# A change to a kernel

A Trainium2 kernel in Tile. Each change is traced through the code before it is run; then its result is given, and at the end why.

## The inputs

From the reference program:

~~~python
kernel_name = 'mk_decoder_preln_d1_seqx_r4_24f6f0'
~~~

The reference program's inputs, by name, type and shape:

~~~text
x: float32 [2, 1024, 256]
ctx_1024: float32 [2, 77, 256]
L0_attn_qkv_w: float32 [256, 768]
L0_attn_qkv_b: float32 [768]
L0_attn_out_w: float32 [256, 256]
L0_attn_out_b: float32 [256]
L0_attn_g_attn: float32 [256]
L0_attn_b_attn: float32 [256]
L0_attn_g1: float32 [256]
L0_attn_b1: float32 [256]
L0_attn_g2: float32 [256]
L0_attn_b2: float32 [256]
L0_attn_w_ctx: float32 [256, 256]
L0_attn_w_x: float32 [256, 256]
L0_attn_b_inl: float32 [256]
L0_attn_ff_w1: float32 [256, 1024]
L0_attn_ff_b1: float32 [1024]
L0_attn_ff_w2: float32 [1024, 256]
L0_attn_ff_b2: float32 [256]
L0_xattn_Wq: float32 [256, 256]
L0_xattn_bq: float32 [256]
L0_xattn_Wk: float32 [256, 256]
L0_xattn_bk: float32 [256]
L0_xattn_Wv: float32 [256, 256]
L0_xattn_bv: float32 [256]
L0_xattn_Wo: float32 [256, 256]
L0_xattn_bo: float32 [256]
L0_ffn_W_in: float32 [2040, 256]
L0_ffn_b_in: float32 [2040]
L0_ffn_W_out: float32 [256, 2040]
~~~

## The kernel

This version passes the check below. Parts that the changes do not touch are left out, as marked.

~~~python
from contextlib import ExitStack
import numpy as np
import concourse.bass as bass
import concourse.tile as tile
from concourse import mybir
from concourse._compat import with_exitstack
from concourse.masks import make_causal_mask, make_identity
F32 = mybir.dt.float32
BF16 = mybir.dt.bfloat16
AF = mybir.ActivationFunctionType
ALU = mybir.AluOpType
AX = mybir.AxisListType
P = 128
B, S, D = 2, 1024, 256
T = 77
H, HD = 16, 16
SLOT = 32
NG = 4
TB = 512
NTB = B * S // TB
BPB = S // TB
NQ = TB // P
DC = D // P
VROW = H * (HD + 1) + SLOT - HD - 1
FF = 1024
NITER, DT = 8, 0.1
EPS = 1e-5
PAR, NODES, INNER, LEAVES = 8, 255, 127, 128
NFP = FF // P // 2
WS = 2 * P * DC
NEG = -1.0e30
SCALE = 0.25
_COLS = {}
# ... lines 34 to 41 left out
NCOLS = _n
_INS = {
    "xtok": (P, NTB * NQ * D), "vecs": (P, NCOLS), "wq": (P, DC * D), "wk": (P, DC * D),
    "wv": (P, DC * D), "vrows": (1, 5 * D), "wo": (P, DC * D), "woT": (P, DC * D),
    "w_ctx": (P, DC * D), "w_x": (P, DC * D), "ff1": (P, NFP * WS), "ff2": (P, NFP * WS),
# ... lines 47 to 49 left out
FULL, ROWS, COLUMNS = (P, P), (SLOT, P), (P, SLOT)
class Op:
    def __init__(self, engine, cost, delay, out, ins, issue, table=None):
        self.engine, self.cost, self.delay, self.issue = engine, cost, delay, issue
        self.table = table
        self.out, self.ins = out, [ap for ap in ins if hasattr(ap, "free_size")]
class Heads:
    def __init__(self, banks, columns, one, read, engine, mask=None):
        self.banks, self.one, self.read, self.engine = banks, one, read, engine
        self.mask, self.steps = mask, len(columns)
        self.mode = FULL if mask else ROWS
        self.span = sum(max(n, P) for n in columns) / 600
        self.left = [0, 2] if engine == "dve" else [2, 0]
        self.reads = []
class Clock:
    HANDOVER = 0.06
    MARGIN = 0.7
    TURNS = {FULL: 0.2, ROWS: 0.215, COLUMNS: 0.135}
    ALONE, MIXED = 1.3, 0.5
    SETS = {AF.Gelu: "gelu", AF.Exp: "exp"}
    def __init__(self, nc):
        self.nc = nc
        self.pe = 0.0
        self.dma = 1.4
        self.at = {"act": 0.0, "dve": 0.0, "pool": 0.0, "dma": 0.8}
        self.written = {}
        self.used = {}
        self.banks = [0.0] * 8
        self.table = None
        self.mode = (P, P)
        self.each = 0.0
        self.children = []
    @staticmethod
    def pieces(ap):
        if not hasattr(ap, "ap"):
            ap = ap[:]
        dims = ap.ap
        starts, width = [ap.offset % (dims[0][0] or 1 << 30)], 0
        for step, n in dims[1:]:
            if step >= P:
                starts = [at + step * i for at in starts for i in range(n)]
            else:
                width += step * (n - 1)
        return {(ap.name, i) for at in starts for i in range(at // P, (at + width) // P + 1)}
    def ready(self, aps):
        return max((self.written.get(p, 0.0) for ap in aps for p in self.pieces(ap)), default=0.0)
    def note(self, at, out, ins):
        for p in self.pieces(out):
            self.written[p] = at
        for ap in (out, *ins):
            for p in self.pieces(ap):
                self.used[p] = max(self.used.get(p, 0.0), at)
    def run(self, op):
        end = self.when(op) + op.cost
        if op.table and op.table != self.table:
            self.table = op.table
            end += 1.3
        self.at[op.engine] = end
        self.note(end + op.delay, op.out, op.ins)
        op.issue()
    def when(self, op):
        before = max((self.used.get(p, 0.0) for p in self.pieces(op.out)), default=0.0)
        if op.engine == "dma":
            before = 0.0
        return max(self.at[op.engine], max(self.ready(op.ins), before) + self.HANDOVER)
    def matmul(self, out, w, x, **kw):
        mode = tuple(SLOT if ap.ap[0][1] == SLOT else P for ap in (w, out))
        n = out.free_size()
        one = max(n / 1200, 0.108) * 2 if x.dtype == F32 else max(n / 2400, 0.056)
        if mode == ROWS:
            one = self.each
        elif mode == COLUMNS:
            one /= 4
        self.array(one, mode, out, w, x)
        return self.nc.tensor.matmul(out, w, x, **kw)
    def evict(self, out, ps, scale=None, bias=None):
        if scale is None and bias is None:
            return [
                self.activation(out, ps, AF.Copy), self.vector("tensor_copy", out, ps)
            ]
        args = (bias, None, ALU.add) if scale is None else (scale, bias, ALU.mult, ALU.add)
        return [
            self.activation(out, ps, AF.Identity, bias=bias, scale=1.0 if scale is None else scale),
            self.vector("tensor_scalar", out, ps, *args),
        ]
    def transpose(self, out, x, ident):
        self.array(0.109, (P, P), out, x)
        return self.nc.tensor.transpose(out, x, ident)
    def array(self, cost, mode, out, *ins):
        cost += self.turn(mode)
        self.mode = mode
        self.pe = max(self.pe, self.ready(ins) + self.HANDOVER) + cost
        self.note(self.pe + 0.14, out, ins)
    def turn(self, mode):
        return self.TURNS[mode] if mode != self.mode else 0.0
    def activation(self, out, x, func, bias=0.0, scale=1.0):
        cost = 0.06 + x.free_size() * 0.00083 + (0.08 if hasattr(bias, "free_size") else 0.0)
        return Op(
            "act", cost, 0.1, out, (x, bias, scale),
            lambda: self.nc.scalar.activation(out, x, func, bias=bias, scale=scale),
            self.SETS.get(func),
        )
    def vector(self, name, out, *args, **kw):
        n = max([out.free_size()] + [a.free_size() for a in args if hasattr(a, "free_size")])
        cost = 0.06 + n * (0.00053 if out.dtype == BF16 else 0.00105)
        psum = any(hasattr(a, "name") and a.name.startswith("bank") for a in args)
        cost += 0.07 if psum and sum(hasattr(a, "free_size") for a in args) > 1 else 0.0
        return Op(
            "dve", cost, 0.085, out, args, lambda: getattr(self.nc.vector, name)(out, *args, **kw)
        )
    def pool(self, name, out, *args, **kw):
        cost = 0.15 + out.free_size() * (0.0009 if name == "affine_select" else 0.0021)
        cost += 0.82 if ALU.pow in args else 0.0
        def issue():
            if name == "affine_select":
                self.nc.gpsimd.affine_select(out=out, in_=args[0], **kw)
            else:
                getattr(self.nc.gpsimd, name)(out, *args, **kw)
        return Op("pool", cost, 0.06, out, args, issue)
    def fill(self, engine, out, value):
        cost = 0.06 + out.free_size() * (0.00083 if engine == "pool" else 0.0007)
        to = self.nc.gpsimd if engine == "pool" else self.nc.vector
        return Op(engine, cost, 0.08, out, (), lambda: to.memset(out, value))
    def move(self, out, src):
        return Op("dma", 0.63, 1.6, out, (src,), lambda: self.nc.sync.dma_start(out=out, in_=src))
    def load(self, out, src, after=None):
        if after is not None:
            self.at["dma"] = max(
                self.at["dma"], max(self.used.get(p, 0.0) for p in self.pieces(after))
            )
        self.at["dma"] += 0.47
        self.dma = max(self.dma, self.at["dma"]) + out.free_size() * 4 * P / 330e3
        self.note(self.dma + 2.0, out, ())
        self.nc.sync.dma_start(out=out, in_=src)
    def store(self, out, src):
        self.at["dma"] = max(self.at["dma"], self.ready((src,))) + 0.47
        self.dma = max(self.dma, self.at["dma"]) + src.free_size() * 4 * P / 330e3
        self.nc.sync.dma_start(out=out, in_=src)
    def free_banks(self):
        return sorted((at, i) for i, at in enumerate(self.banks))
    def take(self, tiles, n):
        got = [i for _, i in self.free_banks()[:n]]
        for i in got:
            self.banks[i] = float("inf")
        return [tiles[i] for i in got]
    def free(self, *tiles):
        for t in tiles:
            self.banks[int(t.name.split("_")[0][4:])] = (
                max(self.used.get(p, 0.0) for p in self.pieces(t)) + self.HANDOVER
            )
    def start(self, need):
        if isinstance(need, Op):
            return self.when(need)
        aps, kind = need[:2]
        if callable(kind):
            return self.pe if kind() else float("inf")
        at = max(self.pe, self.ready(aps) + self.HANDOVER)
        if kind:
            at = max(at, self.free_banks()[kind - 1][0])
        return at
    def choices(self, t, todo):
        need = t["need"]
        if isinstance(need, list):
            need = t["op"] = min(need, key=lambda op: self.when(op) + op.cost + op.delay)
        if isinstance(need, Op) or not isinstance(need[1], Heads):
            at = self.start(need)
            if isinstance(need, Op) or not need[0]:
                return [(at, 0.0, None)]
            worth = max(0.0, self.ready(need[0]) + self.MARGIN - at) + self.turn((need[2:] or [FULL])[0])
            return [(at, worth, None)]
        own = need[1]
        found = [(self.when(op), 0.0, None) for op, _ in own.reads[:1]]
        if not own.left:
            return found
        free = self.free_banks()
        ready = self.ready(need[0]) + self.HANDOVER
        two = max(self.pe, ready, free[3][0])
        one = max(self.pe, ready, free[1][0]) + self.ALONE
        found.append((one, self.turn(own.mode), [(own, own.left[0])]))
        if len(own.left) == 2:
            found.append((two, self.turn(own.mode), [(own, 0), (own, 2)]))
        for u in todo:
            other = None if isinstance(u["need"], (Op, list)) else u["need"][1]
            if not isinstance(other, Heads) or other.engine == own.engine:
                continue
            at = max(two, self.ready(u["need"][0]) + self.HANDOVER)
            for j0 in own.left:
                if 2 - j0 in other.left:
                    worth = self.turn(max(own.mode, other.mode)) - self.MIXED
                    worth += abs(own.span - other.span) / 2
                    found.append((at, worth, [(own, j0), (other, 2 - j0)]))
        return found
    def issue(self, heads):
        heads = [(unit, j0 + i) for unit, j0 in heads for i in range(2)]
        heads = [(unit, j, *unit.banks(1)) for unit, j in heads]
        for unit, j, ps in heads:
            if unit.mask:
                unit.mask(j, ps)
        self.each = max(unit.span for unit, _, _ in heads) / sum(unit.steps for unit, _, _ in heads)
        for step in range(max(unit.steps for unit, _, _ in heads)):
            for unit, j, ps in reversed(heads):
                if step < unit.steps:
                    unit.one(j, ps, step)
        for unit, j, ps in heads:
            reads = unit.read(j, ps)
            last = max(i for i, op in enumerate(reads) if any(ap.name == ps.name for ap in op.ins))
            unit.reads += [(op, ps if i == last else None) for i, op in enumerate(reads)]
            if j % 2:
                unit.left.remove(j - 1)
    def spawn(self, steps):
        self.children.append(steps)
    def beside(self, steps):
        over = []
        def run():
            yield from steps
            over.append(True)
        self.spawn(run())
        return lambda: bool(over)
    def weave(self, *threads):
        todo = [dict(done=[0.0], need=((), None), stages=list(t)) for t in threads]
        def place(t):
            begin, end, cost, _ = t["stages"][0]
            return begin + (end - begin) * t["done"][0] / cost
        def go_on(t):
            pe, stage = self.pe, t["stages"][0]
            try:
                t["need"] = next(t["stages"][0][3])
            except StopIteration:
                t["stages"].pop(0)
                t["done"], t["need"] = [0.0], ((), None)
                if not t["stages"]:
                    todo.remove(t)
            t["done"][0] += self.pe - pe
            for steps in self.children:
                child = (*stage[:3], steps)
                todo.append(dict(done=t["done"], need=((), None), stages=[child]))
            self.children = []
        while todo:
            best = None
            for t in todo:
                for at, worth, heads in self.choices(t, todo):
                    key = round(at + worth, 1), place(t)
                    if best is None or key < best[0]:
                        best = key, at, t, heads
            _, at, now, heads = best
            assert at < 1e6, "no stage can go on"
            need = now["need"]
            if heads:
                pe = self.pe = max(self.pe, at - self.ALONE if len(heads) == 1 else at)
                self.issue(heads)
                for t in todo:
                    if not isinstance(t["need"], (Op, list)):
                        share = sum(u is t["need"][1] for u, _ in heads) / len(heads)
                        t["done"][0] += share * (self.pe - pe)
            elif isinstance(need, (Op, list)):
                self.run(now["op"] if isinstance(need, list) else need)
                go_on(now)
            elif isinstance(need[1], Heads):
                op, ps = need[1].reads.pop(0)
                self.run(op)
                if ps is not None:
                    self.free(ps)
                if not need[1].reads and not need[1].left:
                    go_on(now)
            else:
                self.pe = max(self.pe, at)
                go_on(now)
@with_exitstack
def decoder_kernel(ctx: ExitStack, tc: tile.TileContext, ins: dict, out: bass.AP):
    nc = tc.nc
# ... lines 320 to 325 left out
    PSUM = bass.MemoryType.PSUM
    const = ctx.enter_context(tc.tile_pool(name="const", bufs=1))
    work = ctx.enter_context(tc.tile_pool(name="work", bufs=2))
    psum = ctx.enter_context(tc.tile_pool(name="psum", bufs=1, space=PSUM))
    clock = Clock(nc)
    psums = [psum.tile([P, TB], F32, tag=f"bank{i}", name=f"bank{i}") for i in range(8)]
    def banks(n):
        return clock.take(psums, n)
    def bank():
        return banks(1)[0]
    def atile(name, tag, bufs, shape=(P, DC, TB)):
        return work.tile(list(shape), F32, tag=tag, name=name, bufs=bufs)
    def dtile(name, shape=(P, DC, TB)):
        return work.tile(list(shape), F32, tag="d", name=name, bufs=6)
    def load(name, shape, pool=const, tag=None, **kw):
        t = pool.tile([P, *shape], F32, tag=tag or name, name=name + "_sb", **kw)
        flat = t if len(shape) == 1 else t.rearrange("p a b -> p (a b)")
        clock.load(flat, ins[name])
        return t
    def load_x(tb, tag, bufs=2):
        x = work.tile([P, NQ, D], F32, tag=tag, name=f"{tag}{tb}", bufs=bufs)
        at = tb * NQ * D
        clock.load(x.rearrange("p i d -> p (i d)"), ins["xtok"][:, at : at + NQ * D])
        return x
    class Stream:
        def __init__(self, name, n, each):
            self.name, self.n, self.each, self.tiles = name, n, each, []
        def more(self):
            i = len(self.tiles)
            if i < self.each * NTB:
                name = f"{self.name}{self.n}"
                t = work.tile([P, WS], F32, tag=f"w{name}", name=f"{name}_{i}", bufs=2)
                at = i % self.each * WS
                clock.load(t, ins[name][:, at : at + WS], self.tiles[i - 2] if i > 1 else None)
                self.tiles.append(t)
        def __getitem__(self, i):
            return self.tiles[i].rearrange("p (c f) -> p c f", c=DC)
# ... lines 363 to 370 left out
    vrow = const.tile([P, 4, D], F32, tag="vrow", name="vrow")
# ... lines 372 to 375 left out
    xrow = work.tile([P, D], F32, tag="raw", name="xrow", bufs=2)
# ... lines 377 to 382 left out
    def col(name, i):
        at = _COLS[name][0] + i
        return vecs[:, at : at + 1]
    ident = const.tile([P, P], F32, tag="ident", name="ident")
    make_identity(nc, ident)
    mask32 = work.tile([P, P], F32, name="mask32", tag="d", bufs=6)
    make_causal_mask(nc, mask32, NEG)
    mask, ident16 = (const.tile([P, P], BF16, tag=n, name=n) for n in ("mask", "ident16"))
    half = const.tile([P, NQ], F32, tag="half", name="half")
    nc.gpsimd.memset(half, -0.5)
    clock.at.update(pool=2.5, dve=1.0, act=1.0)
    paths = const.tile([P, 2, P], BF16, tag="paths16", name="paths16")
    w_dx = const.tile([P, DC, D], F32, tag="w_dx", name="w_dx")
    half_b = const.tile([P, 2 * PAR], F32, tag="half_b", name="half_b")
    nmax = [const.tile([P, NG, P], F32, tag=f"nmax{i}", name=f"nmax{i}") for i in range(3)]
    qT = [const.tile([P, NG, TB], F32, tag=f"qT{i}", name=f"qT{i}") for i in range(2)]
    xq = const.tile([P, NG, TB], F32, tag="xq", name="xq")
    kT = const.tile([P, NG, S], F32, tag="kT", name="kT")
    v = const.tile([P, S // P, VROW], F32, tag="v", name="v")
    w_ac = const.tile([P, DC, D], F32, tag="w_ac", name="w_ac")
    b_ac = const.tile([P, DC], F32, tag="b_ac", name="b_ac")
    xk = [const.tile([P, NG, T], F32, tag=f"xk{b}", name=f"xk{b}") for b in range(B)]
    xv = [const.tile([P, 1, VROW], F32, tag=f"xv{b}", name=f"xv{b}") for b in range(B)]
    def zeros(t):
        src = col("shift", 0).to_broadcast([P, t.free_size()])
        return clock.activation(t.rearrange("p g t -> p (g t)"), src, AF.Copy, scale=0.0)
    def ones(t):
        n = H * (HD + 1)
        heads = t[:, :, :n].rearrange("p c (h s) -> p c h s", s=HD + 1)
        return clock.fill("dve", heads[:, :, :, HD], 1.0), clock.fill("dve", t[:, :, n:], 1.0)
    def fill():
        for t in (qT[0], nmax[0], nmax[1]):
            yield clock.fill("dve", t, 0.0)
        yield clock.activation(
            kT.rearrange("p g t -> p (g t)"), col("shift", 0).to_broadcast([P, NG * S]), AF.Copy
        )
        yield clock.vector("tensor_copy", mask, mask32)
        yield clock.vector("tensor_copy", ident16, ident)
        for t in (v, *xv):
            yield from ones(t)
        spare.extend(nmax[:2])
        done.add("filled")
    def fill_late():
# ... lines 426 to 428 left out
        yield clock.activation(w_dx, w_x, AF.Copy, scale=DT * DT)
# ... lines 430 to 433 left out
        at = _COLS["b_in"][0]
        yield clock.vector("tensor_scalar", half_b, vecs[:, at : at + 2 * PAR], 0.5, None, ALU.mult)
        spare.extend(nmax[2:])
        done.add("filled late")
    def mm_cols(ps, w, src, cols, n=TB):
        for c in range(DC):
            clock.matmul(ps, w[:, c, cols], src[:, c, :n], start=c == 0, stop=c == DC - 1)
    def add_row(t, i):
        yield clock.vector("tensor_tensor", t, t, vrow[:, i : i + 1, :].to_broadcast([P, NQ, D]), ALU.add)
    def moments(src, name, tag="mv"):
        stats = work.tile([P, NQ, 6], F32, tag="stats", name=f"stats_{name}", bufs=4)
        mv = work.tile([P, NQ, 2], F32, tag=tag, name=f"mv_{name}", bufs=4)
        for i in range(NQ):
            yield clock.vector("bn_stats", stats[:, i, :], src[:, i, :])
        for i in range(NQ):
            yield clock.vector("bn_aggr", mv[:, i, :], stats[:, i, :])
        return mv
    def inverse_root(mv, a, b, name, tag=""):
        var, rstd, t = (
            work.tile([P, NQ], F32, tag=n, name=f"{n}_{name}", bufs=4)
            for n in ("var", "rs" + tag, "nt")
        )
        yield clock.vector("tensor_scalar", var, mv[:, :, 1], a, b, ALU.mult, ALU.add)
        yield clock.pool("tensor_tensor", rstd, var, half, ALU.pow)
        yield clock.vector("scalar_tensor_tensor", t, rstd, -0.5, rstd, ALU.mult, ALU.mult)
        yield clock.vector("tensor_tensor", t, t, var, ALU.mult)
        yield clock.vector("scalar_tensor_tensor", rstd, t, 1.5, rstd, ALU.add, ALU.mult)
        return rstd
    def scaled(dst, src, mv, rstd):
        for i in range(NQ):
            yield clock.vector(
                "tensor_scalar", dst[:, i, :], src[:, i, :], mv[:, i, 0:1], rstd[:, i : i + 1],
                ALU.subtract, ALU.mult,
            )
    def evicted(ops, *banks):
        yield ops
        clock.free(*banks)
    def features_first(dst, src, name, g=None, b=None):
        made = []
        for c in range(DC):
            yield (src,), 1
            ps = bank()
            for i in range(NQ):
                clock.transpose(
                    ps[:, i * P : (i + 1) * P], src[:, i, c * P : (c + 1) * P], ident
                )
            affine = () if g is None else (col(g, c), col(b, c))
            made.append(clock.beside(evicted(clock.evict(dst[:, c, :], ps, *affine), ps)))
        yield (), lambda: all(m() for m in made)
    def add_tokens_first(dst, src, name):
        made = []
# ... lines 485 to 495 left out
    def add_half(dst, j, ps):
        at = dst[:, 2 * j : 2 * j + 2, :]
        yield clock.vector("tensor_tensor", at, at, ps.rearrange("p (i d) -> p i d", d=D), ALU.add)
        clock.free(ps)
    def project_keys(dst, w, bias, src, n):
        for g in range(NG):
            yield (src,), 1
            ps = bank()
            mm_cols(ps[:, :n], w, src, slice(g * P, (g + 1) * P), n)
            yield clock.evict(dst[:, g, :], ps[:, :n], bias=col(bias, g))
            clock.free(ps)
    def project_slots(dst, w, bias, src, tile, name):
        def chunk(ps, c):
            yield from evicted(clock.evict(tile[:, c, :], ps, bias=col(bias, c)), ps)
            for i in range(2):
                yield from move_heads(dst, tile[i * 4 * HD : (i + 1) * 4 * HD, c, :], 2 * c + i)
        made = []
        for c in range(DC):
            yield (src,), 1
            ps = bank()
            mm_cols(ps, w, src, slice(c * P, (c + 1) * P))
            made.append(clock.beside(chunk(ps, c)))
        yield (), lambda: all(m() for m in made)
    def move_heads(dst, src, g):
        yield clock.move(dst.rearrange("(r s) g n -> r s g n", s=2)[:, 1, g, :], src)
    def project_values(dst, src, w, row, n, name):
        yield (src,), 1
        ps = bank()
        for c in range(DC):
            clock.matmul(ps[:n, :D], src[:, c, :], w[:, c, :], start=c == 0, stop=c == DC - 1)
        yield clock.vector("tensor_tensor",
            dst[:n, : H * (HD + 1)].rearrange("p (h s) -> p h s", s=HD + 1)[:, :, 0:HD],
            ps[:n, :D].rearrange("p (h d) -> p h d", d=HD),
            row[:n, :].rearrange("p (h d) -> p h d", d=HD),
            ALU.add,
        )
        clock.free(ps)
    def weigh(at, av, g, name):
        raw = work.tile([P, TB], F32, tag="raw", name=f"raw_{name}", bufs=2)
        yield clock.evict(raw, av)
        clock.free(av)
        yield (raw,), 1
        tok = bank()
        for i in range(NQ):
            cols = slice(i * P, (i + 1) * P)
            clock.transpose(tok[:, cols], raw[:, cols], ident)
        heads = tok.rearrange("p (k s) -> p k s", s=SLOT)
        den = work.tile([P, TB // SLOT, 1], F32, tag="den", name=f"den_{name}", bufs=2)
        yield clock.vector("reciprocal", den, heads[:, :, HD : HD + 1])
        w = 4 * HD
        yield clock.vector("tensor_tensor",
            at[:, :, g * w : (g + 1) * w].rearrange("p i (j d) -> p i j d", d=HD),
            heads[:, :, 0:HD].rearrange("p (i j) d -> p i j d", j=4),
            den.to_broadcast([P, TB // SLOT, HD]).rearrange("p (i j) d -> p i j d", j=4),
            ALU.mult,
        )
        clock.free(tok)
    def add_project_out(dst, w, src, name):
        made = []
# ... lines 555 to 566 left out
    def slot(h):
        return slice(h * (HD + 1), h * (HD + 1) + SLOT)
    def shift(q, nm):
        yield (nm,), 1
        pt = bank()
        for qi in range(NQ):
            clock.transpose(pt[:, qi * P : (qi + 1) * P], nm[:, qi, :], ident)
        spare.append(nm)
        yield clock.vector("tensor_tensor", q, q, pt, ALU.add)
        clock.free(pt)
    def norms(tb, x):
        mv = block[tb]["mv"] = yield from moments(x, f"pre{tb}", "mvx")
        xc = atile(f"xc{tb}", "xn", 2, (P, NQ, D))
        rstd = yield from inverse_root(mv, 1.0 + EPS, EPS * EPS, f"attn{tb}")
        yield from scaled(xc, x, mv, rstd)
        xn = atile(f"xn{tb}", "xn", 2)
        yield from features_first(xn, xc, f"attn{tb}", "g_attn", "b_attn")
        return xn
# ... lines 585 to 589 left out
        first = blk * NQ
# ... lines 591 to 600 left out
    def weights(tb):
        at = atile(f"at{tb}", "at", 1, (P, NQ, D))
        for g in range(NG):
            yield (), lambda: (tb, g) in done and "gelu" not in done
            done.add("exp")
            yield from weighted(tb, g, qT[tb % 2], at)
            done.remove("exp")
        yield (), lambda: tb == 0 or (tb - 1, "o") in done
        aT = block[tb]["aT"] = atile(f"aT{tb}", "aT", 1)
        yield from features_first(aT, at, f"a{tb}")
        done.add((tb, "aT"))
    def maxima(tb, g, qT):
# ... lines 613 to 616 left out
        tops = work.tile([P, NQ, 4, 2], F32, tag=f"top{tb % 2}", name=f"top{tb}_{g}", bufs=2)
# ... lines 618 to 624 left out
        for parts in units:
            diagonal = parts[0][1] == blk
            def masks(j, ps):
                for _, _, n, at in parts:
                    clock.matmul(
                        ps[:, at + n - P : at + n], ident16, mask, start=at == 0, stop=False,
                        skip_group_check=True,
                    )
            def one(j, ps, i):
                r = slice(j * SLOT, (j + 1) * SLOT)
                qi, k, n, at = parts[i]
                clock.matmul(
                    ps[:, at : at + n], qT[r, g, qi * P : (qi + 1) * P],
                    kT[r, g, k * TB : k * TB + n],
                    start=not diagonal, stop=True, skip_group_check=True,
                )
            def read(j, ps):
                return [
                    clock.vector(
                        "tensor_reduce",
                        tops[:, qi, j, k : k + 1] if blk else slots[:, qi, j : j + 1],
                        ps[:, at : at + n], AX.X, ALU.max, negate=True,
                    )
                    for qi, k, n, at in parts
                ]
            columns = [n for _, _, n, _ in parts]
            k = parts[0][1] * TB
            yield (
                (qT[:, g, :], kT[:, g, k : k + TB]),
                Heads(banks, columns, one, read, "dve", masks if diagonal else None),
            )
        if blk:
            yield clock.vector("tensor_reduce", slots, tops, AX.X, ALU.min)
        yield from shift(qT[:, g, :], nm)
    def cross_maxima(xq, k, g):
        yield (), lambda: bool(spare)
        nm = spare.pop(0)
        slots = nm.rearrange("p i (j s) -> p i j s", s=SLOT)[:, :, :, 0]
        def one(j, ps, qi):
            r = slice(j * SLOT, (j + 1) * SLOT)
            clock.matmul(
                ps[:, qi * T : (qi + 1) * T], xq[r, g, qi * P : (qi + 1) * P], k[r, g, :],
                start=qi == 0, stop=qi == NQ - 1, skip_group_check=True,
            )
        def read(j, ps):
            scores = ps[:, : NQ * T].rearrange("p (i t) -> p i t", t=T)
            return [
                clock.vector("tensor_reduce", slots[:, :, j], scores, AX.X, ALU.max, negate=True)
            ]
        yield (xq[:, g, :], k), Heads(banks, [T] * NQ, one, read, "dve")
        yield from shift(xq[:, g, :], nm)
    def weighted(tb, g, qT, at):
        blk = tb % BPB
        units = [[(kc, 0, 0)] for kc in range(NQ * blk)]
        for kcs in ((0,), (1, 3), (2,)):
            to, parts = 0, []
            for kc in kcs:
                parts.append((NQ * blk + kc, kc * P, to))
                to += TB - kc * P
            units.append(parts)
        p, av, step = {}, [], {"made": -1, "used": -1}
        def with_values():
            for u in range(0, len(units), 2):
                some = range(u, min(u + 2, len(units)))
                yield (), lambda: step["made"] >= some[-1]
                yield [t for i in some for t in p[i]], None if u else 1, COLUMNS
                if u == 0:
                    av.append(bank())
                for i in some:
                    for kc, off, to in units[i]:
                        for j in range(4):
                            clock.matmul(
                                av[0][j * SLOT : (j + 1) * SLOT, off:], v[:, kc, slot(4 * g + j)],
                                p[i][j // 2][:, j % 2, to : to + TB - off],
                                start=i == 0, stop=i == len(units) - 1, skip_group_check=True,
                            )
                step["used"] = some[-1]
        clock.spawn(with_values())
        for u, parts in enumerate(units):
            diagonal = u >= NQ * blk
            columns = [TB - off for _, off, _ in parts]
            n = sum(columns)
            def one(j, ps, i):
                r = slice(j * SLOT, (j + 1) * SLOT)
                kc, off, to = parts[i]
                clock.matmul(
                    ps[:, to : to + TB - off], kT[r, g, kc * P : (kc + 1) * P], qT[r, g, off:],
                    start=True, stop=True, skip_group_check=True,
                )
            def read(j, ps):
                t = p[u][j // 2]
                ops = [clock.activation(t[:, j % 2, :n], ps[:, :n], AF.Exp, scale=SCALE)]
                if j % 2 and diagonal:
                    for _, _, to in parts:
                        d = t[:, :, to : to + P]
                        ops.append(clock.pool(
                            "affine_select", d, d, compare_op=ALU.is_ge, fill=0.0, base=0,
                            pattern=[[0, 2], [1, P]], channel_multiplier=-1,
                        ))
                return ops
            yield (), lambda: step["used"] >= u - 3
            p[u] = [atile(f"p{tb}_{g}_{u}_{j}", "p", 6) for j in range(2)]
            last, first = parts[-1][0] * P + P, parts[0][0] * P
            yield (
                (qT[:, g, :], kT[:, g, first:last]), Heads(banks, columns, one, read, "act")
            )
            step["made"] = u
        yield (), lambda: step["used"] == len(units) - 1
        yield from weigh(at, av[0], g, f"{tb}_{g}")
    def statistics(src, name, tag=""):
        mv = yield from moments(src, name, "mv" + tag)
        rstd = yield from inverse_root(mv, 1.0, EPS, name, tag)
        return mv, rstd
    def layernorm(src, name, g=None, b=None, known=None):
        if known is None:
            known = yield from statistics(src, name)
        xc = dtile(f"xc_{name}", (P, NQ, D))
        yield from scaled(xc, src, *known)
        dst = dtile(f"xn_{name}")
        yield from features_first(dst, xc, name, g, b)
        return dst
    def add_product(ps, w, src):
        for c in range(DC):
            yield (src[:, c, :],), None
            for oc in range(DC):
                clock.matmul(
                    ps[oc][:, :], w[:, c, oc * P : (oc + 1) * P], src[:, c, :],
                    start=False, stop=c == DC - 1, skip_group_check=True,
                )
# ... lines 754 to 784 left out
    def add_chunk(po, src, w, f, n):
        for i in range(NQ):
            if i % 2 == 0:
                yield (src,), None
            clock.matmul(
                po[i // 2][:, i % 2 * D : (i % 2 + 1) * D], src[:, i * P : (i + 1) * P], w,
                start=f == 0 and i % 2 == 0, stop=f == n - 1, skip_group_check=True,
            )
    def feed_forward(tb, x, h0):
# ... lines 794 to 800 left out
        hidden, step = [], {"used": -1}
        into, outof = streams["ff"]
        def outwards():
            for f in range(2 * NFP):
                yield (), lambda: len(hidden) > f
                yield from add_chunk(po, *hidden[f], f, 2 * NFP)
                step["used"] = f
                if f % 2:
                    outof.more()
        clock.spawn(outwards())
        for f in range(2 * NFP):
# ... lines 812 to 818 left out
            yield clock.activation(ht[:, f % 2, :], ps, AF.Gelu, bias=col("ff_b1", f))
            clock.free(ps)
            hidden.append((ht[:, f % 2, :], w2[:, f % 2, :]))
            if f % 2:
                into.more()
        done.remove("gelu")
        yield (), lambda: step["used"] == 2 * NFP - 1
        for j in range(2):
            yield from add_half(x, j, po[j])
    def cross_attention(tb, x):
        k, values = (t[tb // BPB] for t in (xk, xv))
        xn = yield from layernorm(x, f"x{tb}")
        yield from add_row(x, 3)
        yield from project_slots(xq, xwq, "xbq", xn, dtile(f"xqc{tb}"), f"xq{tb}")
        ready = []
        def tops():
            for g in range(NG):
                yield from cross_maxima(xq, k, g)
                ready.append(g)
        clock.spawn(tops())
        at = dtile(f"xat{tb}", (P, NQ, D))
        p, step = {}, {"made": -1, "used": -1}
        def with_values():
            for g in range(NG):
                yield (), lambda: step["made"] >= g
                yield p[g].values(), 1, COLUMNS
                av = bank()
                for j in range(4):
                    clock.matmul(
                        av[j * SLOT : (j + 1) * SLOT, :], values[:T, 0, slot(4 * g + j)],
                        p[g][j // 2 * 2][:T, j % 2, :], start=True, stop=True,
                    )
                step["used"] = g
                yield from weigh(at, av, g, f"x{tb}_{g}")
            step["used"] = NG
        clock.spawn(with_values())
        for g in range(NG):
            p[g] = {}
            def one(j, ps, _):
                r = slice(j * SLOT, (j + 1) * SLOT)
                clock.matmul(ps[:T, :], k[r, g, :], xq[r, g, :], start=True, stop=True)
            def read(j, ps):
                if j % 2 == 0:
                    p[g][j] = dtile(f"xp{tb}_{g}_{j}")
                t = p[g][j // 2 * 2]
                return [clock.activation(t[:T, j % 2, :], ps[:T, :], AF.Exp, scale=SCALE)]
            yield (), lambda: g in ready and step["used"] >= g - 2
            yield (xq[:, g, :],), Heads(banks, [TB], one, read, "act")
            step["made"] = g
        yield (), lambda: step["used"] == NG
        aT = dtile(f"xaT{tb}")
        yield from features_first(aT, at, f"xa{tb}")
        yield from add_project_out(x, xwo, aT, f"xo{tb}")
    def trees(tb):
        x, xn = block[tb]["x"], block[tb]["txn"]
        y = x.rearrange("p i d -> p (i d)").rearrange("p (c t) -> p c t", t=TB)
        acts, step = [], {"used": 0}
        into, outof = streams["trees"]
        def outwards():
            for t in range(0, PAR, 2):
                yield (), lambda: len(acts) > t + 1
                w2 = [outof[tb * PAR + t + n] for n in range(2)]
                if t == 0:
                    yield (acts[0][:, 0, :], w2[0]), 2
                    po = banks(2)
                    for oc in range(DC):
                        for i in range(NQ):
# ... lines 886 to 917 left out
        for t in range(PAR):
            yield (), lambda: step["used"] >= t // 2 * 2 - 2
            w1 = into[tb * PAR + t]
            h, act = (
                work.tile([P, 2, TB], F32, tag="tree", name=f"{n}{tb}_{t}", bufs=5)
                for n in ("th", "ta")
            )
            dec = work.tile([P, TB], BF16, tag="dec", name=f"td{tb}_{t}", bufs=2)
# ... lines 926 to 952 left out
        yield (), lambda: (tb, "trees") in done
    def prepare():
        yield (woT, w_ctx), 1
        ps = bank()
        for dc in range(DC):
            for c in range(DC):
                clock.matmul(
                    ps[:, dc * D : (dc + 1) * D], woT[:, c, dc * P : (dc + 1) * P],
                    w_ctx[:, c, :], start=c == 0, stop=c == DC - 1,
                )
        yield clock.activation(w_ac, ps.rearrange("p (c d) -> p c d", d=D), AF.Copy)
        clock.free(ps)
        for b in range(B):
            src = ctxT[:, :, b * T : (b + 1) * T]
            yield from project_keys(xk[b], xwk, "xbk", src, T)
            yield from project_values(xv[b][:, 0], src, xwv, xrow, T, f"xv{b}")
        yield (w_ctx,), 1
        ps = bank()
        for oc in range(DC):
            for c in range(DC):
                clock.matmul(
                    ps[:, oc : oc + 1], w_ctx[:, c, oc * P : (oc + 1) * P], col("out_b", c),
                    start=c == 0, stop=c == DC - 1,
                )
            yield clock.vector("tensor_scalar",
                b_ac[:, oc : oc + 1], ps[:, oc : oc + 1], col("b_inl", oc), None, ALU.add
            )
        clock.free(ps)
    def opening(tb):
        yield (), lambda: (tb, "projected") in done and (tb == 0 or (tb - 1, "h0") in done)
        x = load_x(tb, "kc", 1)
        h0 = block[tb]["h0"] = atile(f"h0_{tb}", "h0", 1, (P, NQ, D))
        rstd = yield from inverse_root(block[tb]["mv"], 1.0, EPS, f"pre{tb}")
        yield from scaled(h0, x, block[tb]["mv"], rstd)
        yield from add_row(h0, 1)
        yield (), lambda: (tb, "aT") in done
        yield from add_project_out(h0, wo, block[tb]["aT"], f"o{tb}")
        block[tb]["known"] = yield from statistics(h0, f"l1_{tb}", "k")
        done.add((tb, "opened"))
    def middle(tb):
        yield (), lambda: (tb, "opened") in done and "filled late" in done
        h0 = block[tb]["h0"]
        yield from liquid(tb, h0, block[tb]["aT"])
        yield (), lambda: tb < 2 or (tb - 2, "trees") in done
        x = block[tb]["x"] = load_x(tb, "x")
        yield from feed_forward(tb, x, h0)
        done.add((tb, "h0"))
        yield from cross_attention(tb, x)
        def closing():
            block[tb]["txn"] = yield from layernorm(x, f"t{tb}")
            done.add((tb, "middle"))
        clock.spawn(closing())
    def leaves(tb):
        yield (), lambda: (tb, "middle") in done
        yield from trees(tb)
    def scores(tb):
        yield (), lambda: tb == 0 or (tb - 1, "projected") in done
        yield (), lambda: tb < 2 or (tb - 2, "aT") in done
        if tb == 0:
            clock.spawn(fill())
        xn = yield from norms(tb, x0 if tb == 0 else load_x(tb, "xn"))
        if tb == 0:
            clock.spawn(fill_late())
        yield (), lambda: ("filled" if tb == 0 else "filled late") in done
        yield from queries(tb, xn)
    def values(tb):
        yield from weights(tb)
    block = [{} for _ in range(NTB)]
    done, spare = set(), []
    streams = {
        name: [Stream(name, n, each) for n in (1, 2)] for name, each in (("ff", NFP), ("trees", PAR))
    }
    EACH = 220
    def size(tb):
        return 4 * (tb % BPB) + 2.5
    clock.weave(
        [(-120, -60, 12, prepare())]
        + [(EACH * n, EACH * (n + 1), 105, middle(n)) for n in range(NTB)],
        [(EACH * (n + 1) + 110, EACH * (n + 2) + 110, 62, leaves(n)) for n in range(NTB)],
        *(
            [(EACH * (n - 1) - 60, EACH * n - 60, 10 + 4 * size(n), scores(n)) for n in order]
            for order in ((0, 2), (1, 3))
        ),
        [(EACH * n - 60, EACH * n - 30, 5, opening(n)) for n in range(NTB)],
        [(EACH * (n - 1) - 30, EACH * n - 30, 5 + 7 * size(n), values(n)) for n in range(NTB)],
    )
def _rows(w):
    k = w.shape[0] // P
    return np.ascontiguousarray(w.reshape(k, P, -1).transpose(1, 0, 2).reshape(P, -1))
def _parts(w):
    return np.ascontiguousarray(
        w.reshape(P, DC, -1, 2 * P).transpose(0, 2, 1, 3).reshape(P, -1)
    )
def _slots(w, at):
    out = np.zeros((*w.shape[:-1], H, SLOT), np.float32)
    out[..., at::2] = w.reshape(*w.shape[:-1], H, HD)
    return out.reshape(*w.shape[:-1], H * SLOT)
def _cols(v):
    return v.reshape(-1, P).T
def _key_bias(v):
    out = _slots(v, 1).reshape(H, SLOT)
    out[:, 0] = 1.0
    return out.reshape(-1)
def _nodes(w):
    w = w.reshape(PAR, NODES, -1)
    out = np.zeros((PAR, 2 * P, w.shape[-1]), np.float32)
    out[:, :INNER] = w[:, :INNER]
    out[:, P:] = w[:, INNER:]
    return out.reshape(PAR * 2 * P, -1)
def _tree():
    paths = np.zeros((P, 2 * P), np.float32)
    rights = np.zeros(2 * P, np.float32)
    for node in range(NODES):
        at = node if node < INNER else node + 1
        n = node
        while n:
            parent, right = (n - 1) // 2, n % 2 == 0
            paths[parent, at] = 1.0 if right else -1.0
            rights[at] += right
            n = parent
    return paths, rights
def _arrays(a):
# ... lines 1075 to 1081 left out
    shift = np.tile(np.arange(SLOT) == 0, P // SLOT).astype(np.float32)
# ... lines 1083 to 1106 left out
def kernel(**inputs):
# ... lines 1108 to 1111 left out
    ins = {}
    for n, shape in _INS.items():
        assert arrays[f"in_{n}_dram"].shape == shape, (n, arrays[f"in_{n}_dram"].shape, shape)
        ins[n] = nc.dram_tensor(f"in_{n}_dram", shape, F32, kind="ExternalInput").ap()
    out = nc.dram_tensor("out_0_dram", (P, NTB * DC * TB), F32, kind="ExternalOutput").ap()
# ... lines 1117 to 1122 left out
~~~

## The check

Each version is built for the chip and then run in the instruction-level simulator with its race detector on. The run must end, and the outputs must be finite and agree with the reference within bounds. A version can fail by a data race, a semaphore race, a deadlock, NaN or inf, wrong values, a read of memory that it has not written, or a refusal by the build. The simulator fills memory that was never written with NaN and refuses most reads of bytes that still belong to an earlier tile. Tile gives a tile its slot at its first write; tiles of one tag take their slots in the order in which the code first writes them, while other ready work may be reordered; a deadlock over slots is found when the kernel is built.

## Change 1, to the kernel above

~~~diff
--- before.py
+++ after.py
@@ -60,7 +60,11 @@
         self.mode = FULL if mask else ROWS
         self.span = sum(max(n, P) for n in columns) / 600
         self.left = [0, 2] if engine == "dve" else [2, 0]
-        self.reads = []
+        self.over = 0
+    def half(self):
+        return self.over > 1
+    def whole(self):
+        return self.over > 3
 class Clock:
     HANDOVER = 0.06
     MARGIN = 0.7
@@ -216,11 +220,9 @@
             if isinstance(need, Op) or not need[0]:
                 return [(at, 0.0, None)]
             worth = max(0.0, self.ready(need[0]) + self.MARGIN - at) + self.turn((need[2:] or [FULL])[0])
-            return [(at, worth, None)]
+            return [(at, worth + t["stages"][0][3], None)]
         own = need[1]
-        found = [(self.when(op), 0.0, None) for op, _ in own.reads[:1]]
-        if not own.left:
-            return found
+        found = []
         free = self.free_banks()
         ready = self.ready(need[0]) + self.HANDOVER
         two = max(self.pe, ready, free[3][0])
@@ -251,11 +253,16 @@
                 if step < unit.steps:
                     unit.one(j, ps, step)
         for unit, j, ps in heads:
-            reads = unit.read(j, ps)
-            last = max(i for i, op in enumerate(reads) if any(ap.name == ps.name for ap in op.ins))
-            unit.reads += [(op, ps if i == last else None) for i, op in enumerate(reads)]
             if j % 2:
                 unit.left.remove(j - 1)
+        return [(unit, self.reading(unit, unit.read(j, ps), ps)) for unit, j, ps in heads]
+    def reading(self, unit, ops, ps):
+        last = max(i for i, op in enumerate(ops) if any(ap.name == ps.name for ap in op.ins))
+        for i, op in enumerate(ops):
+            yield op
+            if i == last:
+                self.free(ps)
+        unit.over += 1
     def spawn(self, steps):
         self.children.append(steps)
     def beside(self, steps):
@@ -268,12 +275,14 @@
     def weave(self, *threads):
         todo = [dict(done=[0.0], need=((), None), stages=list(t)) for t in threads]
         def place(t):
-            begin, end, cost, _ = t["stages"][0]
+            begin, end, cost = t["stages"][0][:3]
             return begin + (end - begin) * t["done"][0] / cost
+        def beside(stage, done, steps):
+            todo.append(dict(done=done, need=((), None), stages=[(*stage[:4], steps)]))
         def go_on(t):
             pe, stage = self.pe, t["stages"][0]
             try:
-                t["need"] = next(t["stages"][0][3])
+                t["need"] = next(t["stages"][0][4])
             except StopIteration:
                 t["stages"].pop(0)
                 t["done"], t["need"] = [0.0], ((), None)
@@ -281,8 +290,7 @@
                     todo.remove(t)
             t["done"][0] += self.pe - pe
             for steps in self.children:
-                child = (*stage[:3], steps)
-                todo.append(dict(done=t["done"], need=((), None), stages=[child]))
+                beside(stage, t["done"], steps)
             self.children = []
         while todo:
             best = None
@@ -296,21 +304,20 @@
             need = now["need"]
             if heads:
                 pe = self.pe = max(self.pe, at - self.ALONE if len(heads) == 1 else at)
-                self.issue(heads)
-                for t in todo:
-                    if not isinstance(t["need"], (Op, list)):
-                        share = sum(u is t["need"][1] for u, _ in heads) / len(heads)
-                        t["done"][0] += share * (self.pe - pe)
+                reads = self.issue(heads)
+                for t in list(todo):
+                    if isinstance(t["need"], (Op, list)):
+                        continue
+                    unit = t["need"][1]
+                    for u, steps in reads:
+                        if u is unit:
+                            beside(t["stages"][0], t["done"], steps)
+                            t["done"][0] += (self.pe - pe) / len(reads)
+                    if any(u is unit for u, _ in reads) and not unit.left:
+                        go_on(t)
             elif isinstance(need, (Op, list)):
                 self.run(now["op"] if isinstance(need, list) else need)
                 go_on(now)
-            elif isinstance(need[1], Heads):
-                op, ps = need[1].reads.pop(0)
-                self.run(op)
-                if ps is not None:
-                    self.free(ps)
-                if not need[1].reads and not need[1].left:
-                    go_on(now)
             else:
                 self.pe = max(self.pe, at)
                 go_on(now)
@@ -649,10 +656,10 @@
                 ]
             columns = [n for _, _, n, _ in parts]
             k = parts[0][1] * TB
-            yield (
-                (qT[:, g, :], kT[:, g, k : k + TB]),
-                Heads(banks, columns, one, read, "dve", masks if diagonal else None),
-            )
+            heads = Heads(banks, columns, one, read, "dve", masks if diagonal else None)
+            yield (qT[:, g, :], kT[:, g, k : k + TB]), heads
+            yield (), heads.half
+        yield (), heads.whole
         if blk:
             yield clock.vector("tensor_reduce", slots, tops, AX.X, ALU.min)
         yield from shift(qT[:, g, :], nm)
@@ -671,7 +678,9 @@
             return [
                 clock.vector("tensor_reduce", slots[:, :, j], scores, AX.X, ALU.max, negate=True)
             ]
-        yield (xq[:, g, :], k), Heads(banks, [T] * NQ, one, read, "dve")
+        heads = Heads(banks, [T] * NQ, one, read, "dve")
+        yield (xq[:, g, :], k), heads
+        yield (), heads.whole
         yield from shift(xq[:, g, :], nm)
     def weighted(tb, g, qT, at):
         blk = tb % BPB
@@ -682,11 +691,11 @@
                 parts.append((NQ * blk + kc, kc * P, to))
                 to += TB - kc * P
             units.append(parts)
-        p, av, step = {}, [], {"made": -1, "used": -1}
+        p, av, step, made = {}, [], {"used": -1}, []
         def with_values():
             for u in range(0, len(units), 2):
                 some = range(u, min(u + 2, len(units)))
-                yield (), lambda: step["made"] >= some[-1]
+                yield (), lambda: len(made) > some[-1] and all(made[i].whole() for i in some)
                 yield [t for i in some for t in p[i]], None if u else 1, COLUMNS
                 if u == 0:
                     av.append(bank())
@@ -725,10 +734,9 @@
             yield (), lambda: step["used"] >= u - 3
             p[u] = [atile(f"p{tb}_{g}_{u}_{j}", "p", 6) for j in range(2)]
             last, first = parts[-1][0] * P + P, parts[0][0] * P
-            yield (
-                (qT[:, g, :], kT[:, g, first:last]), Heads(banks, columns, one, read, "act")
-            )
-            step["made"] = u
+            made.append(Heads(banks, columns, one, read, "act"))
+            yield (qT[:, g, :], kT[:, g, first:last]), made[-1]
+            yield (), made[-1].half
         yield (), lambda: step["used"] == len(units) - 1
         yield from weigh(at, av[0], g, f"{tb}_{g}")
     def statistics(src, name, tag=""):
@@ -837,10 +845,10 @@
                 ready.append(g)
         clock.spawn(tops())
         at = dtile(f"xat{tb}", (P, NQ, D))
-        p, step = {}, {"made": -1, "used": -1}
+        p, step, made = {}, {"used": -1}, []
         def with_values():
             for g in range(NG):
-                yield (), lambda: step["made"] >= g
+                yield (), lambda: len(made) > g and made[g].whole()
                 yield p[g].values(), 1, COLUMNS
                 av = bank()
                 for j in range(4):
@@ -863,8 +871,9 @@
                 t = p[g][j // 2 * 2]
                 return [clock.activation(t[:T, j % 2, :], ps[:T, :], AF.Exp, scale=SCALE)]
             yield (), lambda: g in ready and step["used"] >= g - 2
-            yield (xq[:, g, :],), Heads(banks, [TB], one, read, "act")
-            step["made"] = g
+            made.append(Heads(banks, [TB], one, read, "act"))
+            yield (xq[:, g, :],), made[-1]
+            yield (), made[-1].half
         yield (), lambda: step["used"] == NG
         aT = dtile(f"xaT{tb}")
         yield from features_first(aT, at, f"xa{tb}")
@@ -1026,15 +1035,15 @@
     def size(tb):
         return 4 * (tb % BPB) + 2.5
     clock.weave(
-        [(-120, -60, 12, prepare())]
-        + [(EACH * n, EACH * (n + 1), 105, middle(n)) for n in range(NTB)],
-        [(EACH * (n + 1) + 110, EACH * (n + 2) + 110, 62, leaves(n)) for n in range(NTB)],
+        [(-120, -60, 12, 0.0, prepare())]
+        + [(EACH * n, EACH * (n + 1), 105, 0.0, middle(n)) for n in range(NTB)],
+        [(EACH * (n + 1) + 110, EACH * (n + 2) + 110, 62, 0.2, leaves(n)) for n in range(NTB)],
         *(
-            [(EACH * (n - 1) - 60, EACH * n - 60, 10 + 4 * size(n), scores(n)) for n in order]
+            [(EACH * (n - 1) - 60, EACH * n - 60, 10 + 4 * size(n), 0.0, scores(n)) for n in order]
             for order in ((0, 2), (1, 3))
         ),
-        [(EACH * n - 60, EACH * n - 30, 5, opening(n)) for n in range(NTB)],
-        [(EACH * (n - 1) - 30, EACH * n - 30, 5 + 7 * size(n), values(n)) for n in range(NTB)],
+        [(EACH * n - 60, EACH * n - 30, 5, 0.0, opening(n)) for n in range(NTB)],
+        [(EACH * (n - 1) - 30, EACH * n - 30, 5 + 7 * size(n), 0.0, values(n)) for n in range(NTB)],
     )
 def _rows(w):
     k = w.shape[0] // P
~~~

### Trace

1. The hunks in order.
 - `Heads`: the `reads` list goes; `over`, `half()` (over > 1) and `whole()` (over > 3) come.
 - `choices`: `Heads` no longer offers its pending reads, and a stage bias `[3]` is added to matmul needs.
 - `issue`: returns one `reading` generator per head instead of appending to `unit.reads`.
 - `weave`: stage tuples have five fields, and each `reading` becomes its own thread.
 - `maxima`: waits `half` per unit and `whole` on the last; touches `tops`, `slots`, `nm`.
 - `cross_maxima`: waits `whole`.
 - `weighted`: list `made`; tag "p", 6 slots.
 - `cross_attention`: list `made`; tag "d".
 - The stage list: a bias of 0.2 for `leaves`, otherwise 0.0.

2. Tuple shapes. `place` takes `[:3]`, `go_on` takes `[4]`, `choices` takes `[3]`, and a child is `(*stage[:4], steps)`, five fields. All six stage lists carry the extra number. No index is off.

3. Do the closures see the wrong loop variable, now that reads run later? `[(unit, self.reading(unit, unit.read(j, ps), ps)) ...]` calls `unit.read` inside `issue`, before any `go_on`. The op lists are built eagerly, and each op's lambda binds the parameters of `activation`, `vector` or `pool`. `one` also runs within `issue`. `reading` receives `ops` and `ps` as arguments. Closed.

4. Could a thread be advanced twice or never? `for t in list(todo)` works on a snapshot. A thread whose `unit.left` is empty takes `go_on` once. With half issues, left goes [2,0] to [0] to [], and only the second advances. Each `reading` ends with `unit.over += 1`, so four heads give over = 4 and `whole` holds. Banks are freed after the last op that reads them. No waiter is stranded.

5. `maxima`: `yield (), heads.whole` tests only the last unit, while earlier units were only asked for `half`. Can an earlier unit's reductions still be unissued? Their threads are older in `todo`, share the same `done` list and so the same `place`, and `key < best[0]` is strict, so the older wins a tie. For blk 1 `tops` holds 4*4*2 = 32 elements, one piece of the clock, so the `used` delay is equal for all. For blk 0 the delay of 0.085 + 0.06 can let one younger op past, after which the older ties again. All four reads of the last unit would have to overtake; the printed clock does not lead there. The unit lists in `maxima` are left out. Small risk, noted.

6. `weighted`, slots of "p". `step["used"] >= u - 3` still precedes `p[u]`, so live tiles are those of u-2, u-1, u: six for six slots. The consumer now waits `all(made[i].whole() for i in some)`. First writes of two units may interleave, but never more than six are unreleased. The next group waits for `used == len(units) - 1`. No slot cycle.

7. `weighted`, order inside one unit. `read(j)` for odd j in a diagonal unit gives Exp into `t[:, j % 2, :n]` followed by `affine_select` on `d = t[:, :, to : to + P]`, which covers the halves of both j-1 and j. Before the change `unit.reads` was one FIFO, so Exp of j-1 was always issued before the select. Now j-1 and j are separate threads. Does anything hold the select of j behind Exp of j-1? `reading` just yields op after op; no `reading` thread tests `over`. No line orders the two; only the clock does.

8. The clock by hand, tb 0, g 0, u 0: columns [512], diagonal. `span` = 512/600 = 0.853. If both halves issue together, four heads of one step give `each` = 0.213. `for unit, j, ps in reversed(heads)` issues j = 3, 2, 1, 0, so the banks are ready at t, t+0.21, t+0.43, t+0.64. An Exp costs 0.06 + 512*0.00083 = 0.485. The reading threads stand in `todo` in the order 0, 1, 2, 3.
 With ScalarE idle, j = 3 has the smallest time and runs first, ending at t+0.485. Now j = 1 and j = 2 are both available at t+0.485 with equal `place`, and the older, j = 1, is taken; ScalarE moves to t+0.97.
 The next candidates are Exp of j = 2 at t+0.97 and the select of j = 3 at t+0.485+0.1+0.06 = t+0.645 on an idle Pool. The select is chosen. It is issued before Exp of j = 2 has been issued at all.

9. With the table switch: `run` adds 1.3 when `op.table != self.table`, which holds at the first Exp of the kernel and after each Gelu phase. Then j = 3 ends at t+1.785 with all others ready; j = 0 runs, then the select of j = 3 (E+0.16) precedes j = 1 and j = 2 (E+0.485). The same misorder results.

10. Is the joint issue needed? If only j = 2, 3 go (alone, or beside a `dve` unit), j = 3 ends first, then j = 2 is available at E and the select at E+0.16, so the order is right unless another ScalarE op with an earlier `place` (an eviction, for instance) takes E first. If ScalarE is backlogged, the four go in order 0, 1, 2, 3 and nothing goes wrong. So the fault depends on the issue pattern. `two` beats `one` by `ALONE` = 1.3 whenever four banks are free, and mixing needs a waiting `dve` unit. There are 16 (tb, g) pairs with three diagonal units each, so 96 pairs of heads, and each group begins after `weigh` has drained its predecessor. At least one bad pair looks likely, though the full schedule cannot be formed here.

11. What the chip would do then. Tile records dependencies in program order, so the select is ordered after Exp of j = 3 only; Exp of j = 2 comes later as a write after it. Pool reads the j = 2 half of tile `p[0][1]`, whose slot was given at the first write by j = 3. Those bytes were never written under this tile: in the simulator NaN fill on first use of the slot, an earlier tile's data on reuse. Exp of j = 2 would afterwards overwrite the half unmasked, so causality would be lost as well, but the read comes first.

12. Remaining places. `cross_attention`: `p[g][j]` is made in the eager `read` for even j, before odd j looks it up; the value matmuls wait `made[g].whole()`, and no op there spans two heads. `cross_maxima` waits `whole` before `shift`. The 0.2 bias changes only the order of choice.

13. Weighing. Build, tuples, slots and banks hold. The waits of `maxima` rest on the clock but appear kept. Another unguarded dependence is the select over both halves of the pair; with reversed matmul order and an idle ScalarE the greedy choice places it ahead of its partner's Exp. It is possible rather than certain on the unseen whole schedule, yet likely over 96 pairs. It would appear as a read of bytes not written by that tile.

Verdict before the run: it reads memory that it has not written, or goes out of bounds (chance of passing: 36 in 100).

### Result

The version read memory that it had not written, or went out of bounds.

~~~text
RuntimeError: Attempt to read data for sbuf tensor p3_3_6_0_4719 (id: 513) accessed memory that's potentially conflicting with
  - p3_3_3_0_4638 (line 344, id: 496)
~~~

## Trying a fix

Step 7 found it: p3_3_6_0 is the tile of heads 0 and 1 in diagonal unit 6. The `affine_select` over both halves read one before its Exp, in bytes last held by p3_3_3_0. Each select must cover only its own head. Step 5's last-unit wait in `maxima` is mended too.

~~~diff
--- before.py
+++ after.py
@@ -630,4 +630,5 @@
                 at += (qi + 1) * P
             units.append(parts)
+        made = []
         for parts in units:
             diagonal = parts[0][1] == blk
@@ -658,7 +659,8 @@
             k = parts[0][1] * TB
             heads = Heads(banks, columns, one, read, "dve", masks if diagonal else None)
+            made.append(heads)
             yield (qT[:, g, :], kT[:, g, k : k + TB]), heads
             yield (), heads.half
-        yield (), heads.whole
+        yield (), lambda: all(h.whole() for h in made)
         if blk:
             yield clock.vector("tensor_reduce", slots, tops, AX.X, ALU.min)
@@ -724,10 +726,10 @@
                 t = p[u][j // 2]
                 ops = [clock.activation(t[:, j % 2, :n], ps[:, :n], AF.Exp, scale=SCALE)]
-                if j % 2 and diagonal:
+                if diagonal:
                     for _, _, to in parts:
-                        d = t[:, :, to : to + P]
+                        d = t[:, j % 2, to : to + P]
                         ops.append(clock.pool(
                             "affine_select", d, d, compare_op=ALU.is_ge, fill=0.0, base=0,
-                            pattern=[[0, 2], [1, P]], channel_multiplier=-1,
+                            pattern=[[1, P]], channel_multiplier=-1,
                         ))
                 return ops
~~~

Each reading thread now yields its Exp and then a select over that same half, so no order between heads matters, and `whole` still covers every select. `maxima` waits for all its units. The count of "p" tiles stays six. The risks are the two-dimensional form of the select and a new greedy order from the extra Pool instructions, which could expose another order that rests on the clock. Both look small. Chance of passing: 85 in 100.

The patched version passed the check.

The run confirms that the pair's select was the fault behind the message; the patched version was not run on a chip. It cures this: each select reads only what its own thread wrote. It gives up one instruction per pair and part, so twice as many `affine_select` are issued. "Each select must cover only its own head" is too strong: one select issued after both Exps would do. The `maxima` hunk was not tested alone.

## Why change 1 failed

The rule comes from the code: a diagonal `affine_select` reads `t[:, :, to : to + P]`, both halves of a tile, while each Exp writes only `t[:, j % 2, :n]`. Program order must therefore put both Exps of a pair before it. Before the change the single FIFO `unit.reads` did so. A chip would be harmed too (not run): head 0 would later be overwritten unmasked and lose causality.

The trace in hindsight. Step 7 decided it, and step 11 carried it to a read of a half not yet written. Step 8 is false in its order. A new `reading` thread starts with `need=((), None)`, which `choices` offers only at `self.pe`, here the end of the fourth matmul. Threads 0 and 1 are therefore started first, and the Exp of j = 1 is ready no later than that, so it is taken before thread 3 has offered any operation. With an idle ScalarE and no other work the order is j = 1, 0, 2, 3, and both selects follow their inputs. Step 9 and the idle-ScalarE reason in step 13 inherit the error. The opening that remains is the one in step 10, where another ScalarE operation comes between the two Exps of a pair.

The example in steps 8 and 9 is `p[0][1]` at tb 0, while the run failed at tb 3 on the other pair of a group's last unit, so the exact schedule was a guess, as step 10 admitted. The message, with units 3 and 6, agrees with step 6's count of three units for six slots.

Step 5 rested on the left-out unit list of `maxima`. The patched version waits for all units there.

To carry over. When one in-order list of operations is split into concurrently scheduled threads, look for an operation that reads more than its own thread wrote, such as a select over both halves of a shared tile, and find the line that still puts the other writer first.
